# A change to a kernel

A Trainium2 kernel in raw Bass. Each change is traced through the code before it is run; then its result is given, and at the end why.

## The inputs

The reference program's inputs, by name, type and shape:

~~~text
L0_attn_hidden_states: float32 [2, 2048, 256]
L0_attn_Wq: float32 [256, 256]
L0_attn_bq: float32 [256]
L0_attn_Wqa: float32 [256, 16]
L0_attn_bqa: float32 [16]
L0_attn_Wk: float32 [256, 256]
L0_attn_bk: float32 [256]
L0_attn_Wka: float32 [256, 16]
L0_attn_bka: float32 [16]
L0_attn_Wt: float32 [256, 256]
L0_attn_bt: float32 [256]
L0_ffn_norm_weight: float32 [256]
L0_ffn_router_w: float32 [8, 256]
L0_ffn_sw1: float32 [256, 1024]
L0_ffn_sb1: float32 [1024]
L0_ffn_sw2: float32 [1024, 256]
L0_ffn_sb2: float32 [256]
L0_ffn_ew1: float32 [8, 256, 1024]
L0_ffn_eb1: float32 [8, 1024]
L0_ffn_ew2: float32 [8, 1024, 256]
L0_ffn_eb2: float32 [8, 256]
~~~

## The kernel

This version passes the check below. Parts that the changes do not touch are left out, as marked.

~~~python
from contextlib import ExitStack
import numpy as np
import concourse.bass as bass
from concourse import mybir
ALU = mybir.AluOpType
ACT = mybir.ActivationFunctionType
F32 = mybir.dt.float32
F32R = mybir.dt.float32r
BF16 = mybir.dt.bfloat16
I32 = mybir.dt.int32
U32 = mybir.dt.uint32
X = mybir.AxisListType.X
# ... lines 13 to 17 left out
B, S = 2, 2048
T = B * S
NT = T // P
# ... lines 21 to 24 left out
ROWS = {"S": 4, "A": 4, "B": 2, "C": 1}
PATTERN = "BACABBACABACABBACABACACABAC"
NA, NBT, NCT = (PATTERN.count(k) for k in "ABC")
SLOTS = NA + NBT + NCT
# ... lines 29 to 31 left out
SA = 5
SZ = SH - SA
# ... lines 34 to 48 left out
C_CUM = C_RHO + SLOTS * E
# ... lines 50 to 65 left out
def build(nc, x, consts, attn, norm, bt, wpack, b1pack, b2pack, out):
    with ExitStack() as ctx:
# ... lines 68 to 75 left out
        x_sb = sb("x_sb", [P, NT, D])
# ... lines 77 to 101 left out
        slots = sb("slots", [P, SLOTS + 2 * NBT + 4 * NCT])
        eid = sb("eid", [P, SLOTS], I32)
# ... lines 104 to 130 left out
        bcmp = flat[:, 0:(SLOTS + NBT + 2 * NCT) * E].rearrange("p (n e) -> p n e", e=E)
# ... lines 132 to 177 left out
        bk_ = spare[:, 1, 896:1024].rearrange("p (b k h) -> p b k h", b=B, k=KD)
        crow, chi = xin[0:2, 0, 0, 0:D], xin[0:2, 0, 1, 0:D]
        lgT = flat[:, 0:1024].rearrange("p (r n) -> p r n", r=2)
        x_rows = x.rearrange("b (t p) d -> p (b t) d", p=P)
        out_rows = out.rearrange("b (t p) d -> p (b t) d", p=P)
        zs_rows = zs.rearrange("(n p) d -> p n d", p=P)
        ys_rows = ys.rearrange("(k n p) d -> k p n d", k=2, p=P)
        lanes = cst[:, C_LANE:C_LANE + P].rearrange("p (o j) -> p o j", o=1)
        tiles = cst[:, C_TILE:C_TILE + NP].rearrange("p (n o) -> p n o", o=1)
        C_POOL, C_HEAD = 0, D
        C_FOLD, C_SB, C_SUM, C_MAX = 0, 2 * P, 2 * P, 3 * P
        def wide(ap, n):
            return ap.rearrange("p (o n) -> p o n", o=1).to_broadcast([ap.shape[0], P // n, n])
        first_loaded = [sem(f"first_loaded{t}") for t in range(2 * CH)]
        x_loaded = [sem(f"x_loaded{c}") for c in range(NC)]
        cst_loaded, table_loaded, att_loaded, fold_loaded = sem("cst_loaded"), sem("table_loaded"), sem("att_loaded"), sem("fold_loaded")
        nw_loaded, bt_loaded, rw_ready = sem("nw_loaded"), sem("bt_loaded"), sem("rw_ready")
        raw_loaded = [sem("raw_loaded0"), sem("raw_loaded1")]
        b_loaded = [sem("b_loaded0"), sem("b_loaded1")]
        w_hi = [sem("w1_hi"), sem("w2_hi")]
        w_lo = [sem("w1_lo"), sem("w2_lo")]
        xhi_ready, xlo_ready = sem("xhi_ready"), sem("xlo_ready")
        hhi_ready, hlo_ready, rank_read = sem("hhi_ready"), sem("hlo_ready"), sem("rank_read")
        xin_loaded = [sem("xin_loaded0"), sem("xin_loaded1")]
        z_stored = [sem(f"z_stored{i}") for i in range(4)]
        unit_hot_ready, lane_hot_ready, value_hot_ready = sem("unit_hot_ready"), sem("lane_hot_ready"), sem("value_hot_ready")
        found_ps = sem("found_ps")
        y_stored = [sem(f"y_stored{r}") for r in range(4)]
        idx_ready = sem("idx_ready")
        bias_loaded = sem("bias_loaded")
        half_added, bias_added = sem("half_added"), sem("bias_added")
        dve_step, pool_step = sem("dve_step"), sem("pool_step")
        var_ready, rstd_ready, fill_ready = sem("var_ready"), sem("rstd_ready"), sem("fill_ready")
        nmr_ready, xn_even, xn_odd = sem("nmr_ready"), sem("xn_even"), sem("xn_odd")
        xnT_ps, xnT_ready = sem("xnT_ps"), sem("xnT_ready")
        fold_ps, aq_ready = sem("fold_ps"), sem("aq_ready")
        def by_batch(name):
            return [sem(f"{name}{b}") for b in range(B)]
        score_ps, rowmax_ready, rowmaxT_ps = by_batch("score_ps"), by_batch("rowmax_ready"), by_batch("rowmaxT_ps")
        headmax_ready, max_ps, bias_ready = by_batch("headmax_ready"), by_batch("max_ps"), by_batch("bias_ready")
        prob_ready, probT_ps, probT_ready = by_batch("prob_ready"), by_batch("probT_ps"), by_batch("probT_ready")
        pooled_ps, rsum_ready, pooled_div = by_batch("pooled_ps"), by_batch("rsum_ready"), by_batch("pooled_div")
        pooledT_ps, pooled_sb, headed_ps = by_batch("pooledT_ps"), by_batch("pooled_sb"), by_batch("headed_ps")
        gk_ready, key_ps, key_ready = by_batch("gk_ready"), by_batch("key_ps"), by_batch("key_ready")
        mix_ready, m_ps, m_ready, crow_ready = by_batch("mix_ready"), by_batch("m_ps"), by_batch("m_ready"), by_batch("crow_ready")
        proj_ps, x1_ready = sem("proj_ps"), sem("x1_ready")
        var2_ready, zscale_ready = sem("var2_ready"), sem("zscale_ready")
        z_even, z_odd, zT_ps, zT_ready = sem("z_even"), sem("z_odd"), sem("zT_ps"), sem("zT_ready")
        nmr2_ready = sem("nmr2_ready")
        logits_sb, lgT_ps = sem("logits_sb"), sem("lgT_ps")
        logits_ps, el_ready, onehot_ready = sem("logits_ps"), sem("el_ready"), sem("onehot_ready")
        rank_ps, routed = sem("rank_ps"), sem("routed")
        up_ps, hid_ready, down_done, out_done = sem("up_ps"), sem("hid_ready"), sem("down_done"), sem("out_done")
        blkT_ps = sem("blkT_ps")
        combined_half = sem("combined_half")
        token_rows = [sem(f"token_rows{r}") for r in range(RING)]
        combined, out_stored = sem("combined"), sem("out_stored")
        kinds = "S" * SA + PATTERN + "S" * SZ
        NG = len(kinds)
        nrow = [ROWS[k] for k in kinds]
        steps = [4 if k == "C" else 2 * ROWS[k] for k in kinds]
        G0 = [sum(steps[:g]) for g in range(NG + 1)]
        L0 = [sum(2 * r for r in nrow[:g]) for g in range(NG + 1)]
        lows_before = [L0[g] + max(0, j - 2 if kinds[g] == "C" else j) for g in range(NG) for j in range(steps[g])]
        Q0 = [sum(nrow[:g]) for g in range(NG + 1)]
        use = [min(max(g - SA + 1, 0), SLOTS + 1) for g in range(NG)]
        nth = [kinds[:g].count(kinds[g]) for g in range(NG)]
        late_w1 = [g > 0 and kinds[g - 1] + kinds[g] == "CA" for g in range(NG)]
# ... lines 246 to 252 stand in the diff
        by_act = [t for t in range(NT) if t not in by_dve]
        block = ctx.enter_context(nc.Block())
        @block.sync
        def _(sp):
            def load_x(c):
                sp.dma_start(x_sb[:, c * CH:(c + 1) * CH, :],
                             x_rows[:, c * CH:(c + 1) * CH, :]).then_inc(x_loaded[c], 16)
            for t in range(2 * CH):
                sp.dma_start(x_sb[:, t:t + 1, :], x_rows[:, t:t + 1, :]).then_inc(first_loaded[t], 16)
            load_x(2)
            sp.dma_start(cst[:, 0:C_EYE], consts[:, 0:C_EYE]).then_inc(cst_loaded, 16)
            load_x(3)
            sp.dma_start(att[:, 0:A_WQ], attn[:, 0:A_WQ]).then_inc(fold_loaded, 16)
            for c in range(4, NC):
                load_x(c)
            sp.dma_start(att[:, A_WQ:A_ALL], attn[:, A_WQ:A_ALL]).then_inc(att_loaded, 16)
            sp.dma_start(nw[:, :], norm).then_inc(nw_loaded, 16)
            sp.dma_start(cst[:, C_EYE:C_ALL], consts[:, C_EYE:C_ALL]).then_inc(table_loaded, 16)
            sp.dma_start(bt_bc[:, :], bt.to_broadcast([P, D])).then_inc(bt_loaded, 16)
            def matrix(u, h, e):
                if u >= 1:
                    sp.wait_ge(w_lo[h], u)
                src = wpack[e] if isinstance(e, int) else wpack[bass.ds(e, 1)].rearrange("a p n -> (a p) n")
                sp.dma_start(raw[:, h, :], src[:, h * W2:(h + 1) * W2]).then_inc(raw_loaded[h], 16)
            def biases(u, e):
                if isinstance(e, int):
                    one, two = b1pack[e], b2pack[e:e + 1, :]
                else:
                    one, two = b1pack[bass.ds(e, 1)].rearrange("a p n -> (a p) n"), b2pack[bass.ds(e, 1), :]
                sp.dma_start(b1[:, u % 2, :], one).then_inc(b_loaded[u % 2], 16)
                sp.dma_start(b2[:, u % 2, :], two.to_broadcast([P, D])).then_inc(b_loaded[u % 2], 16)
            matrix(0, 0, E)
            matrix(0, 1, E)
            biases(0, E)
            sp.dma_start(b2s[:, :], b2pack[E:E + 1, :].to_broadcast([P, D])).then_inc(bias_loaded, 16)
            for c in range(NC):
                sp.wait_ge(z_even, 2 * (c + 1))
                sp.wait_ge(z_odd, 2 * (c + 1))
                sp.dma_start(zs_rows[:, c * CH:(c + 1) * CH, :],
                             z_sb[:, c * CH:(c + 1) * CH, :]).then_inc(z_stored[c // 2], 16)
            def store_rows(n):
                t = 2 * n
                sp.wait_ge(combined, 2 * n + 2)
                if t >= 4 * SA:
                    sp.wait_ge(out_done, Q0[SA + SLOTS] + t - 4 * SA + 2)
                sp.dma_start(out_rows[:, t:t + 2, :], x_sb[:, t:t + 2, :]).then_inc(out_stored, 16)
            def expert_id(j):
                return sp.value_load(eid[0:1, slot_of[j]:slot_of[j] + 1], min_val=0, max_val=E - 1)
            sp.wait_ge(routed, 1)
            e = expert_id(0)
            matrix(1, 0, e)
            matrix(1, 1, e)
            biases(1, e)
            e = expert_id(1)
            matrix(2, 0, e)
            for j in range(SLOTS):
                g, u = SA + j, j + 1
                matrix(u + 1, 1, e)
                if u + 2 <= SLOTS + 1:
                    after = expert_id(j + 2) if j + 2 < SLOTS else E
                    matrix(u + 2, 0, after)
                sp.wait_ge(out_done, Q0[g])
                biases(u + 1, e)
                e = after
            for r in range(4):
                sp.wait_ge(y_stored[r], 16 * len(range(r, QX, 4)))
            sp.wait_ge(w_lo[1], SLOTS + 2)
# ... lines 320 to 330 left out
        def _(pool):
# ... lines 332 to 346 left out
            def scatter(j, q):
                n = Q0[SA + j] - Q0[SA] + q
                y = unit_of[j] + q
                pool.wait_ge(out_done, Q0[SA + j] + q + 1)
# ... lines 351 to 357 left out
            for j in range(3):
                for q in range(nrow[SA + j]):
                    gather(j, q)
            for j in range(SLOTS):
                if j + 3 < SLOTS:
                    for q in range(nrow[SA + j + 3]):
                        gather(j + 3, q)
                for q in range(nrow[SA + j]):
                    scatter(j, q)
        @block.tensor
        def _(pe):
# ... lines 369 to 503 left out
                mm(psT[:, 1, 0:NT * E], tri_hot[:, 0, :], ones_hot[:], start=True, stop=True)
                mm(psT[:, 1, NT * E:2 * NT * E], tri_hot[:, 1, :], ones_hot[:], start=True, stop=True).then_inc(rank_ps, 1)
            def turn(j):
                pe.wait_ge(xin_loaded[j % 2], 16 * rows_of_side[j])
                if j == 0:
                    pe.wait_ge(idx_ready, 1)
                for q in range(nrow[SA + j]):
                    for k in range(KD):
                        last = nc.tensor.transpose(psT[:, k, q * P:(q + 1) * P], xin[:, j % 2, q, k * P:(k + 1) * P], ident)
                last.then_inc(blkT_ps, 1)
            def find(i):
                pe.wait_ge(lane_hot_ready, i + 1)
                pe.wait_ge(value_hot_ready, i + 1)
                for n in range(PAIRS):
                    last = mm(psT[:, 0, 0:2 * CW], lane_hot[:, i % 2, n, :],
                              value_hot[i % 2][:, n].rearrange("p s c -> p (s c)"),
                              start=(i == 0 and n == 0), stop=(i == NP // PAIRS - 1 and n == PAIRS - 1))
                last.then_inc(found_ps, 1)
            def up_rows(g):
                slot = 2 * use[g] % 4
                pe.wait_ge(w_lo[0], use[g] + 1)
                pe.wait_ge(xlo_ready, g + 1)
                for j in range(2):
                    n = G0[g] + j
                    pe.wait_ge(hid_ready, n - 3)
                    acc = psU[:, n % 4, :]
                    cols = [slice(k * H + j * 512, k * H + (j + 1) * 512) for k in range(KD)]
                    for k in range(KD):
                        mm(acc, xhl[:, k, 0, 0:P], whi[slot][:, cols[k]], start=(k == 0), stop=False)
                        mm(acc, xhl[:, k, 0, 0:P], wlo[slot][:, cols[k]], start=False, stop=False)
                    for k in range(KD):
                        last = mm(acc, xhl[:, k, 1, 0:P], whi[slot][:, cols[k]], start=False, stop=(k == KD - 1))
                    last.then_inc(up_ps, 1)
            def turn_hidden(g):
                for j in range(2):
                    n = G0[g] + 2 + j
                    pe.wait_ge(hid_ready, n - 1)
                    for i in range(4):
                        last = nc.tensor.transpose(psU[:, n % 4, i * P:(i + 1) * P], hid[:, (n - 2) % 4, i * P:(i + 1) * P], ident)
                    last.then_inc(up_ps, 1)
            def up(g, slot, groups=None):
                pe.wait_ge(xhi_ready, g + 1)
                rows, per = nrow[g] * P, 4 // nrow[g]
                for j in groups or range(2 * nrow[g]):
                    n = G0[g] + j
                    if n >= 4:
                        pe.wait_ge(hid_ready, n - 3)
                    for i in range(per):
                        acc = psU[:, n % 4, i * rows:(i + 1) * rows]
                        cols = [slice(k * H + (j * per + i) * P, k * H + (j * per + i + 1) * P) for k in range(KD)]
                        for k in range(KD):
                            mm(acc, whi[slot][:, cols[k]], xhl[:, k, 0, 0:rows], start=(k == 0), stop=False)
                        for k in range(KD):
                            mm(acc, wlo[slot][:, cols[k]], xhl[:, k, 0, 0:rows], start=False, stop=False)
                        if j == 0 and i == 0:
                            pe.wait_ge(xlo_ready, g + 1)
                        for k in range(KD):
                            last = mm(acc, whi[slot][:, cols[k]], xhl[:, k, 1, 0:rows], start=False, stop=(k == KD - 1))
                    last.then_inc(up_ps, 1)
            def down(g, slot):
                rows = nrow[g] * P
                for q in range(nrow[g]):
                    n = Q0[g] + q
                    if n >= 2:
                        pe.wait_ge(out_done, n - 1)
                    acc = psD[:, n % 2, :].rearrange("p (s n) -> p s n", s=2)
                    late = kinds[g] == "S" and g > SA and q == 0
                    if q == nrow[g] - 1 and kinds[g + 1:g + 2] == "C":
# ... lines 572 to 583 stand in the diff
                        if q == 0 and c * rows % 512 == 0:
                            pe.wait_ge(hlo_ready, L0[g] + c * rows // 512 + 1)
                        part = slice(c * rows + q * P, c * rows + (q + 1) * P)
                        return mm(acc[:, 1, :], hlo[:, part], whi[slot][:, c * D:(c + 1) * D], start=False, stop=(c == MH - 1))
                    first = MH - 1 if late else 4 if kinds[g] == "C" else MH
                    early = MH - 2 if late else 4 if kinds[g] == "C" else 0
                    for c in range(first):
                        high(c)
                    if q == nrow[g] - 1 and kinds[g + 1:g + 2] == "C":
                        turn_hidden(g + 1)
                    for c in range(early):
                        rest(c)
                    for c in range(first, MH):
                        high(c)
                    for c in range(early, MH):
                        last = rest(c)
                    last.then_inc(down_done, 1)
                    if g == 0 and q == 2:
                        ranks()
                    if g == FIND:
                        find(1 + q)
                    if g == FIND + 1 and q < 2:
                        find(6 + q)
            pe.wait_ge(fill_ready, 1)
            for _ in range(18):
                mm(psU[:, 3, 0:256], flat[:, 0:P], flat[:, 0:256], start=True, stop=True)
            pe.wait_ge(cst_loaded, 16)
            for q in range(4):
                turn_rows(q)
            fold_query()
            for q in range(4, 8):
                turn_rows(q)
            score(0, 0)
            busy(psU[:, 3, 0:256], 1)
            turn_max(0, 0)
            turn_rows(8)
            spread_max(0, 0)
            turn_rows(9)
            turn_rows(10)
            turn_probs(0, 0)
            turn_rows(11)
            pool_rows(0, 0)
            busy(psU[:, 3, 0:256], 1)
            turn_pooled(0, 0)
            project_pooled(0, 0)
            turn_rows(12)
            turn_rows(13)
            fold_key(0)
            turn_rows(14)
            score(0, 1)
            turn_rows(15)
            turn_max(0, 1)
            busy(psU[:, 3, 0:256], 1)
            spread_max(0, 1)
            score(1, 0)
            turn_probs(0, 1)
            turn_max(1, 0)
            pool_rows(0, 1)
            spread_max(1, 0)
            pe.wait_ge(xnT_ready, NT // 2)
            busy(psT[:, 0, 0:256], 1)
            turn_pooled(0, 1)
            turn_probs(1, 0)
            project_pooled(0, 1)
            pool_rows(1, 0)
            mix(0)
            turn_pooled(1, 0)
            project(0)
# ... lines 652 to 708 left out
            for g in range(NG):
                u = use[g]
                if kinds[g] != "C":
                    pe.wait_ge(w_lo[0], u + 1)
                    up(g, 2 * u % 4, range(4, 8) if g == 0 else None)
                if 0 <= g + 1 - SA < SLOTS:
                    turn(g + 1 - SA)
# ... lines 716 to 722 left out
        def _(act):
# ... lines 724 to 767 left out
            def turned_hi(g):
                rows = nrow[g] * P
                if kinds[g] == "S":
                    if g:
                        act.wait_ge(up_ps, G0[g])
                    else:
                        act.wait_ge(z_stored[0], 32)
                    for k in range(KD):
                        last = nc.scalar.activation(xhl[:, k, 0, :], xT[:, nth[g], k, :], copy)
                else:
                    act.wait_ge(blkT_ps, g - SA + 1)
                    for k in range(KD):
                        last = nc.scalar.activation(xhl[:, k, 0, 0:rows], psT[:, k, 0:rows], copy, scale=nw[:, k:k + 1])
                last.then_inc(xhi_ready, 1)
            def rows_outs(first, end):
                for q in range(first, end):
                    rows_out(q)
            def z_outs(first, end):
                for q in range(first, end):
                    z_out(q)
            normalise_odd(0)
            rows_outs(0, 4)
            normalise_odd(1)
            rows_outs(4, 8)
            normalise_odd(2)
            rows_out(8)
            exponentials(0, 0)
            rows_out(9)
            probs_out(0, 0)
            rows_outs(10, 12)
            pooled_out(0, 0)
            normalise_odd(3)
            rows_outs(12, 16)
            exponentials(0, 1)
            probs_out(0, 1)
            split_hi(0, 0, 0)
            pooled_out(0, 1)
            exponentials(1, 0)
            probs_out(1, 0)
            pooled_out(1, 0)
            mix_out(0)
            split_hi(1, 0, 1)
            exponentials(1, 1)
            z_rows_odd(0)
            probs_out(1, 1)
            act.wait_ge(nw_loaded, 16)
            z_out(0)
            z_out(1)
            pooled_out(1, 1)
            z_out(2)
            mix_out(1)
            z_out(3)
            z_rows_odd(1)
            z_outs(4, 8)
            z_rows_odd(2)
            turned_hi(0)
            z_outs(8, 10)
            def evict(g, j):
                u, rows, per = use[g], nrow[g] * P, 4 // nrow[g]
                n = G0[g] + j
                act.wait_ge(up_ps, n + 1)
                if n >= 4:
                    act.wait_ge(hlo_ready, lows_before[n - 4] + 1)
                if kinds[g] == "C" and j < 2:
                    nc.scalar.activation(hid[:, n % 4, :], psU[:, n % 4, :], copy).then_inc(hid_ready, 1)
                    return
                for i in range(per):
                    m = (j - 2 if kinds[g] == "C" else j) * per + i
# ... lines 836 to 842 stand in the diff
            def hidden(g):
                act.wait_ge(b_loaded[use[g] % 2], 32 * (use[g] // 2 + 1))
                for j in range(steps[g]):
                    evict(g, j)
            act.wait_ge(b_loaded[0], 32)
            act.wait_ge(z_stored[1], 32)
            act.wait_ge(z_stored[2], 32)
            evict(0, 0)
            z_out(10)
            evict(0, 1)
            z_out(11)
            logits_out(0)
            evict(0, 2)
            z_outs(12, 14)
            evict(0, 3)
            z_outs(14, 16)
            logits_out(1)
            def row_values(i):
                act.wait_ge(unit_hot_ready, i + 1)
                nc.scalar.activation(value_hot[i % 2][:, :, 0, :], unit_hot[i % 2][:], copy,
                                     scale=cst[:, C_ROW:C_ROW + 1]).then_inc(value_hot_ready, 1)
            for r in range(2):
                act.wait_ge(lgT_ps, r + 1)
                nc.scalar.activation(
                    pr[:, r * 16:(r + 1) * 16, :].rearrange("p (g i) e -> p i g e", g=4),
                    psT[:, r, :].rearrange("p (i g e) -> p i g e", i=4, g=4)[:, :, :, 0:E],
                    ACT.Exp, scale=-1.0).then_inc(el_ready, 1)
            act.wait_ge(z_stored[3], 32)
            for j in range(4, 8):
                evict(0, j)
            for g in range(NG):
                if g:
                    hidden(g)
                if g == FIND:
                    row_values(2)
                if g + 1 < NG:
                    turned_hi(g + 1)
                if g == FIND:
                    row_values(3)
                    row_values(4)
                    row_values(5)
                if g == FIND - 1:
                    row_values(0)
                    row_values(1)
                if g == FIND + 1:
                    row_values(6)
                    row_values(7)
                    act.wait_ge(found_ps, NP // PAIRS)
                if g == 0:
                    act.wait_ge(rank_ps, 1)
                    nc.scalar.activation(posm[:], psT[:, 1, 0:NT * E].rearrange("p (t e) -> p e t", e=E), copy)
                    nc.scalar.activation(tot[:], psT[:, 1, NT * E:2 * NT * E].rearrange("p (t e) -> p e t", e=E),
                                         copy).then_inc(rank_read, 1)
                if g + 1 < NG and use[g + 1] > use[g]:
                    u = use[g + 1]
                    if g == SA - 1:
                        split_hi(0, u, 2 * u % 4)
                        act.wait_ge(xlo_ready, RING)
                    else:
                        act.wait_ge(down_done, Q0[g])
                    split_hi(1, u, (2 * u + 1) % 4)
                    if u + 1 <= SLOTS + 1 and not late_w1[g + 1]:
                        act.wait_ge(up_ps, G0[g + 1])
                        split_hi(0, u + 1, 2 * (u + 1) % 4)
        @block.vector
        def _(dve):
            count = [0]
            def link(ins):
# ... lines 911 to 1045 left out
            def turned_lo(g):
                dve.wait_ge(xhi_ready, g + 1)
                rows = nrow[g] * P
                for k in range(KD):
                    if kinds[g] == "S":
                        last = V.tensor_tensor(xhl[:, k, 1, :], xT[:, nth[g], k, :], xhl[:, k, 0, :].bitcast(F32), ALU.subtract)
                    else:
                        last = V.scalar_tensor_tensor(xhl[:, k, 1, 0:rows], psT[:, k, 0:rows], nw[:, k:k + 1],
                                                      xhl[:, k, 0, 0:rows].bitcast(F32), ALU.mult, ALU.subtract)
# ... lines 1055 to 1065 left out
            folded_query()
            first_moments(2)
            helpers()
            row_max(0, 0)
            offsets(2)
            normalise_even(16, 20)
            head_max(0, 0)
            normalise_even(20, 24)
            softmax_bias(0, 0)
            stats_of(6)
            first_moments(3)
            reciprocal_sum(0, 0)
            offsets(3)
            normalise_even(24, 28)
            add_groups(0, 0)
            normalise_even(28, 32)
            dve.wait_ge(table_loaded, 16)
            pooled_query(0)
            folded_key(0)
            row_max(0, 1)
            head_max(0, 1)
            softmax_bias(0, 1)
            row_max(1, 0)
            head_max(1, 0)
            reciprocal_sum(0, 1)
            softmax_bias(1, 0)
            add_groups(0, 1)
            pooled_key(0)
            reciprocal_sum(1, 0)
            dve.wait_ge(bt_loaded, 16)
            bias_row(0)
            add_groups(1, 0)
            first_lo(0, 0)
            pooled_query(1)
            add_rows(0)
            folded_key(1)
            add_rows(1)
            add_rows(2)
            row_max(1, 1)
            head_max(1, 1)
            second_moments(0)
            add_rows(4)
            softmax_bias(1, 1)
            z_rows_even(0)
            add_rows(5)
            add_rows(6)
            reciprocal_sum(1, 1)
            V.tensor_copy(rwT.rearrange("p k n -> p (k n)"), rw_in).then_inc(rw_ready, 1)
            first_lo(0, 1)
            add_groups(1, 1)
            pooled_key(1)
            second_moments(1)
            bias_row(1)
            z_rows_even(1)
            first_lo(1, 0)
            add_rows(8)
            add_rows(9)
            first_lo(1, 1)
            add_rows(10)
            second_moments(2)
            add_rows(12)
            z_rows_even(2)
            add_rows(13)
            add_rows(14)
            second_moments(3)
            turned_lo(0)
            z_rows_even(3)
            def low(g, j):
# ... lines 1134 to 1142 stand in the diff
                                ALU.subtract).then_inc(hlo_ready, 1)
            def lows(g, first, end):
                for j in range(first, end):
                    low(g, j)
            def hidden(g):
                if late_w1[g]:
                    low(g, 0)
                    whole_half(use[g] + 1, 0)
                    lows(g, 1, 3)
                    whole_half(use[g] + 1, 1)
                    lows(g, 3, 8)
                else:
                    lows(g, 0, 2 * nrow[g])
            def whole_half(u, n):
                half = slice(n * W2 // 2, (n + 1) * W2 // 2)
                slot = 2 * u % 4
                dve.wait_ge(raw_loaded[0], 16 * (u + 1))
                V.tensor_copy(whi[slot][:, half], raw[:, 0, half]).then_inc(w_hi[0], 1)
                half_lo(0, u, n)
            def out_rows_of(g, q):
                n, u = Q0[g] + q, use[g]
                acc = psD[:, n % 2, :].rearrange("p (s n) -> p s n", s=2)
                if kinds[g] == "S":
                    row = x_sb[:, 4 * nth[g] + q, :]
                    if g > SA:
                        dve.wait_ge(bias_added, NT)
                    dve.wait_ge(down_done, n + 1)
                    V.tensor_tensor(row, acc[:, 0, :], row, ALU.add).then_inc(half_added, 1)
                else:
                    y = n - Q0[SA]
                    row = yo[:, y % 4, :]
                    dve.wait_ge(b_loaded[u % 2], 32 * (u // 2 + 1))
                    dve.wait_ge(down_done, n + 1)
                    if y >= 4:
                        dve.wait_ge(y_stored[y % 4], 16 * (y // 4))
                    V.tensor_tensor(row, acc[:, 0, :], b2[:, u % 2, :], ALU.add).then_inc(half_added, 1)
                dve.wait_ge(half_added, n + 1)
                V.tensor_tensor(row, acc[:, 1, :], row, ALU.add).then_inc(out_done, 1)
            def half_lo(h, u, n):
                half = slice(n * W2 // 2, (n + 1) * W2 // 2)
                slot = (2 * u + h) % 4
                dve.wait_ge(w_hi[h], 2 * u + n + 1)
                last = V.tensor_tensor(wlo[slot][:, half], raw[:, h, half], whi[slot][:, half].bitcast(F32), ALU.subtract)
                if n:
                    last.then_inc(w_lo[h], 1)
            def finish(g):
                u = use[g] + 1
                fresh = g + 1 < NG and use[g + 1] == u
                ahead = fresh and u + 1 <= SLOTS + 1 and not late_w1[g + 1]
                if g + 1 < NG:
                    turned_lo(g + 1)
                if nrow[g] == 4:
                    if g == SA - 1:
                        half_lo(0, u, 0)
                        half_lo(0, u, 1)
                    out_rows_of(g, 0)
                    if fresh:
                        half_lo(1, u, 0)
                    out_rows_of(g, 1)
                    if fresh:
                        half_lo(1, u, 1)
                    out_rows_of(g, 2)
                    if ahead:
                        half_lo(0, u + 1, 0)
                        half_lo(0, u + 1, 1)
                    if kinds[g + 1] != "C":
                        out_rows_of(g, 3)
                    if kinds[g] == "A" and kinds[g + 1] != "C":
                        shared_bias(nth[g])
                else:
                    half_lo(1, u, 0)
                    half_lo(1, u, 1)
                    for q in range(nrow[g]):
# ... lines 1216 to 1219 left out
            def shared_bias(i):
                if i == 0:
                    dve.wait_ge(bias_loaded, 16)
                    dve.wait_ge(out_done, 4 * SA)
# ... lines 1224 to 1237 left out
            lows(0, 0, 4)
# ... lines 1239 to 1242 left out
            lows(0, 4, 8)
# ... lines 1244 to 1305 left out
            def experts_of_slots():
                rho = cst[:, C_RHO:C_RHO + SLOTS * E].rearrange("p (n e) -> p n e", e=E)
                first = 0
                for row, skip in ((0, 0), (1, NA), (2, NA + NBT)):
                    n = SLOTS - skip
# ... lines 1311 to 1315 left out
                four, two, one = slots[:, 0:SLOTS], slots[:, SLOTS:SLOTS + nB], slots[:, SLOTS + nB:SLOTS + nB + nC]
                more, most = slots[:, SLOTS + nB + nC:SLOTS + 2 * nB + nC], slots[:, SLOTS + 2 * nB + nC:SLOTS + 2 * nB + 2 * nC]
# ... lines 1318 to 1324 left out
                link(V.tensor_scalar(four, four, float(E - 1), None, ALU.min))
                V.tensor_copy(eid[:], four).then_inc(routed, 1)
            def lane_and_unit():
                whole = pos[:].rearrange("p k t -> p (k t)")
                units, rest = part[:, 0, :], part[:, 1, :]
                V.tensor_scalar(units, whole, 7, None, ALU.logical_shift_right)
                link(V.tensor_scalar(rest, whole, P - 1, None, ALU.bitwise_and))
                V.tensor_copy(place[:, 0, :], units)
                link(V.tensor_copy(place[:, 1, :], rest))
            def hot(i):
                pair = slice(i * PAIRS, (i + 1) * PAIRS)
                unit, lane = (place[:, s, pair].rearrange("p (n o) -> p n o", o=1) for s in range(2))
                if i >= 2:
                    dve.wait_ge(found_ps, i - 1)
                V.tensor_tensor(unit_hot[i % 2][:], lanes[:, :, 0:CW].to_broadcast([P, PAIRS, CW]),
                                unit.to_broadcast([P, PAIRS, CW]), ALU.is_equal).then_inc(unit_hot_ready, 1)
                V.tensor_tensor(lane_hot[:, i % 2], lanes.to_broadcast([P, PAIRS, P]),
                                lane.to_broadcast([P, PAIRS, P]), ALU.is_equal)
                dve.wait_ge(unit_hot_ready, i + 1)
                V.tensor_tensor(value_hot[i % 2][:, :, 1, :], unit_hot[i % 2][:],
                                tiles[:, pair].to_broadcast([P, PAIRS, CW]), ALU.mult).then_inc(lane_hot_ready, 1)
            def rows_of_slots():
                dve.wait_ge(found_ps, NP // PAIRS)
                row, tile = psT[:, 0, 0:CW], psT[:, 0, CW:2 * CW]
                V.tensor_copy(found[:, 0, :], row)
                link(V.tensor_scalar(found[:, 1, :], row, 0.0, float(2 * T + 1), ALU.is_equal, ALU.mult))
                link(V.scalar_tensor_tensor(found[:, 2, :], tile, float(P), found[:, 0, :], ALU.mult, ALU.add))
                V.scalar_tensor_tensor(dst[:], found[:, 2, :], -1.0, found[:, 1, :], ALU.add, ALU.add).then_inc(idx_ready, 1)
                dve.wait_ge(idx_ready, 1)
                V.tensor_scalar(src[:], dst[:], T - 1, None, ALU.bitwise_and).then_inc(idx_ready, 1)
            counts()
            out_rows_of(0, 2)
            out_rows_of(0, 3)
            low(1, 0)
            places()
            lows(1, 1, 4)
            experts_of_slots()
            lows(1, 4, 8)
            whole_positions()
            out_rows_of(1, 0)
            own_positions()
            out_rows_of(1, 1)
            lane_and_unit()
            turned_lo(2)
            out_rows_of(1, 2)
            hot(0)
            out_rows_of(1, 3)
            hot(1)
            hidden(2)
            for q in range(4):
                hot(2 + q)
                out_rows_of(2, q)
                if q == 0:
                    turned_lo(3)
            lows(3, 0, 4)
            hot(6)
            lows(3, 4, 8)
            out_rows_of(3, 0)
            hot(7)
            out_rows_of(3, 1)
            turned_lo(4)
            out_rows_of(3, 2)
            out_rows_of(3, 3)
            rows_of_slots()
            for g in range(4, SA + SLOTS):
                hidden(g)
                if kinds[g] == "C":
                    out_rows_of(g - 1, 3)
                    shared_bias(nth[g - 1])
                finish(g)
            def combine(n, summed):
                r = n % RING
                dve.wait_ge(token_rows[r], 32 * (n // RING + 1))
                dve.wait_ge(out_done, Q0[SA + SLOTS] + max(0, 2 * n + 2 - 4 * SA) if summed else 4 * SA)
                for k in range(2):
                    for i in range(2):
                        t = 2 * n + i
                        if k:
                            dve.wait_ge(combined_half, t + 1)
                        V.scalar_tensor_tensor(x_sb[:, t, :], ring[r][:, k, i, :], top[:, 6 + k, t:t + 1], x_sb[:, t, :],
# ... lines 1405 to 1418 stand in the diff
    c = np.zeros((P, C_ALL), np.float32)
    p = np.arange(P)
    c[:, C_ID:C_ID + P] = np.eye(P)
    c[:, C_TRI:C_TRI + P] = p[:, None] < p[None, :]
    c[:, C_ONE:C_ONE + P] = 1
    c[:, C_EYE:C_EYE + KD * D] = np.eye(D).reshape(KD, P, D).transpose(1, 0, 2).reshape(P, KD * D)
    feature = np.arange(KD)[None, :, None] * P + p[:, None, None]
    c[:, C_HM:C_HM + KD * NH] = (feature // (D // NH) == np.arange(NH)).reshape(P, KD * NH)
    c[:, C_IOTA:C_IOTA + NT * E] = np.tile(np.arange(E), NT)
    c[:, C_SCAN:C_SCAN + E * NT] = np.tile(np.arange(NT) > 0, E)
    c[:, C_THR:C_THR + E * MAXU] = np.tile(np.arange(MAXU) * P, E)
    first = np.concatenate([np.arange(NA) * 4 * P, ROW_B + np.arange(NBT) * 2 * P, ROW_C + np.arange(NCT) * P])
    c[:, C_RHO:C_RHO + SLOTS * E] = np.repeat(first, E)
    c[:, C_CUM:C_CUM + 3 * E] = np.tile(np.arange(E) > 0, 3)
    c[:, C_LANE:C_LANE + P] = np.arange(P)
    c[:, C_TILE:C_TILE + NP] = np.arange(NP)
    c[:, C_ROW] = p + 1
    c[1, C_HILO] = -1
    return c
def rows_first(m):
    return np.ascontiguousarray(m.reshape(KD, P, -1).transpose(1, 0, 2).reshape(P, -1))
def kernel(**inputs):
    import concourse.bacc as bacc
    from concourse.bass_utils import run_bass_kernel_spmd
    a = {k: np.asarray(v) for k, v in inputs.items()}
    A, F = "L0_attn_", "L0_ffn_"
    heads = lambda m: np.concatenate([m, np.zeros((D, 32 - NH), np.float32)], 1)
    head_bias = lambda v: np.concatenate([v, np.zeros(32 - NH, np.float32)] * 4)[:, None]
    attn = np.concatenate([
        rows_first(a[A + "Wq"].T), rows_first(heads(a[A + "Wqa"])), rows_first(heads(a[A + "Wka"])),
        rows_first(a[A + "bq"]), rows_first(a[A + "bk"]),
        rows_first(np.concatenate([a[F + "router_w"].T, np.zeros((D, 32 - E), np.float32)], 1)), head_bias(a[A + "bqa"]), head_bias(a[A + "bka"]),
        rows_first(a[A + "Wq"]), rows_first(a[A + "Wk"]), rows_first(a[A + "Wt"]), rows_first(a[A + "Wk"].T)], 1)
    w1 = np.concatenate([a[F + "ew1"], a[F + "sw1"][None]])
    w2 = np.concatenate([a[F + "ew2"], a[F + "sw2"][None]])
    w1 = w1.reshape(E + 1, KD, P, H).transpose(0, 2, 1, 3).reshape(E + 1, P, W2)
    w2 = w2.reshape(E + 1, MH, P, D).transpose(0, 2, 1, 3).reshape(E + 1, P, W2)
    arrays = {
        "x": a[A + "hidden_states"],
        "consts": constants(),
        "attn": attn,
        "norm": rows_first(a[F + "norm_weight"]),
        "bt": a[A + "bt"][None],
        "wpack": np.concatenate([w1, w2], 2),
        "b1pack": np.concatenate([a[F + "eb1"], a[F + "sb1"][None]]).reshape(E + 1, MH, P).transpose(0, 2, 1),
        "b2pack": np.concatenate([a[F + "eb2"], a[F + "sb2"][None]]),
    }
    nc = bacc.Bacc("TRN2", target_bir_lowering=False, num_devices=1)
    feeds, args = {}, []
    for name, v in arrays.items():
        v = np.ascontiguousarray(v)
        feeds["in_" + name] = v
        args.append(nc.dram_tensor("in_" + name, v.shape, mybir.dt.from_np(v.dtype), kind="ExternalInput").ap())
    out = nc.dram_tensor("out", (B, S, D), F32, kind="ExternalOutput").ap()
    build(nc, *args, out)
    return run_bass_kernel_spmd(nc, [feeds], core_ids=[0]).results[0]["out"]
~~~

## The check

Each version is built for the chip and then run in the instruction-level simulator with its race detector on. The run must end, and the outputs must be finite and agree with the reference within bounds. A version can fail by a data race, a semaphore race, a deadlock, NaN or inf, wrong values, a read of memory that it has not written, or a refusal by the build. The simulator fills memory that was never written with NaN and refuses most reads of bytes that still belong to an earlier tile.

## Change 1, to the kernel above

~~~diff
--- before.py
+++ after.py
@@ -246,7 +246,8 @@
         slot_of = [nth[g] + {"A": 0, "B": NA, "C": NA + NBT}[kinds[g]] for g in range(SA, SA + SLOTS)]
         unit_of = [{"A": 4 * nth[g], "B": 4 * NA + 2 * nth[g], "C": 4 * NA + 2 * NBT + nth[g]}[kinds[g]]
                    for g in range(SA, SA + SLOTS)]
-        casts = [4 + sum(2 * nrow[f] for f in range(g) if kinds[f] in "BC") for g in range(NG)]
+        high_by_dve = [j < 4 if g == 0 else kinds[g] in "BC" or (g >= SA + SLOTS and j % 4 == 3) for g in range(NG) for j in range(2 * nrow[g])]
+        casts = [sum(high_by_dve[:i + 1]) for i in range(L0[NG - 1] + 2 * nrow[-1])]
         QX = Q0[SA + SLOTS] - Q0[SA]
         rows_of_side = [sum(nrow[SA + i] for i in range(j + 1) if i % 2 == j % 2) for j in range(SLOTS)]
         by_dve = [t for a, z in GRP for t in range(a, z) if t % 2 == 0 or (z <= 16 and t == z - 1)]
@@ -572,12 +573,11 @@
                         up_rows(g + 1)
                     def high(c):
                         if q == 0 and c * rows % 512 == 0:
-                            if g == 0 and c < 4:
-                                pe.wait_ge(hhi_ready, c + 1)
-                            elif nrow[g] == 4:
-                                pe.wait_ge(hid_ready, G0[g] + c + 1)
+                            j = c * rows // 512
+                            if high_by_dve[L0[g] + j]:
+                                pe.wait_ge(hhi_ready, casts[L0[g] + j])
                             else:
-                                pe.wait_ge(hhi_ready, casts[g] + c * rows // 512 + 1)
+                                pe.wait_ge(hid_ready, G0[g] + j + 1)
                         part = slice(c * rows + q * P, c * rows + (q + 1) * P)
                         mm(acc, hhi[:, part], wpair[slot][:, :, c * D:(c + 1) * D], start=(c == 0), stop=False)
                     def rest(c):
@@ -836,7 +836,7 @@
                     acc = psU[:, n % 4, i * rows:(i + 1) * rows]
                     last = nc.scalar.activation(hid[:, n % 4, i * rows:(i + 1) * rows], acc, ACT.Relu,
                                                 bias=b1[:, u % 2, m:m + 1])
-                    if rows == 512 and (g or j >= 4):
+                    if rows == 512 and not high_by_dve[L0[g] + j]:
                         last = nc.scalar.activation(hhi[:, j * 512:(j + 1) * 512], acc, ACT.Relu,
                                                     bias=b1[:, u % 2, m:m + 1])
                 last.then_inc(hid_ready, 1)
@@ -1134,9 +1134,9 @@
                 n = G0[g] + (j + 2 if kinds[g] == "C" else j)
                 part = slice(j * 512, (j + 1) * 512)
                 dve.wait_ge(hid_ready, n + 1)
-                if nrow[g] < 4 or (g == 0 and j < 4):
+                if high_by_dve[L0[g] + j]:
                     V.tensor_copy(hhi[:, part], hid[:, n % 4, :]).then_inc(hhi_ready, 1)
-                    dve.wait_ge(hhi_ready, (casts[g] if g else 0) + j + 1)
+                    dve.wait_ge(hhi_ready, casts[L0[g] + j])
                     if kinds[g] == "C":
                         dve.wait_ge(down_done, Q0[g])
                 V.tensor_tensor(hlo[:, part], hid[:, n % 4, :], hhi[:, part].bitcast(F32),
@@ -1405,14 +1405,19 @@
                                                ALU.mult, ALU.add).then_inc(combined if k else combined_half, 1)
             done = 0
             for g in range(SA + SLOTS, NG):
-                hidden(g)
+                lows(g, 0, 2)
+                combine(done, 2 * done + 2 <= 4 * nth[g])
+                lows(g, 2, 5)
+                combine(done + 1, 2 * done + 4 <= 4 * nth[g])
+                lows(g, 5, 8)
+                done += 2
                 if g + 1 < NG:
                     turned_lo(g + 1)
                 for q in range(4):
                     if 2 * done > 4 * nth[g] + q:
                         dve.wait_ge(combined, 4 * nth[g] + q + 1)
                     out_rows_of(g, q)
-                    while done < NT // 2 and done < 2 * (4 * (g - SA - SLOTS) + q + 1):
+                    if done < NT // 2:
                         combine(done, 2 * done + 2 <= 4 * nth[g] + q + 1)
                         done += 1
 def constants():
~~~

### Trace

1. The hunks in order.
- Hunk 1 replaces `casts` (per group) with flat lists `high_by_dve` and `casts`, indexed `L0[g] + j`.
- Hunk 2 rewrites the waits in `high` on `hhi_ready` and `hid_ready`.
- Hunk 3 changes which parts of `hhi` ACT writes in `evict`.
- Hunk 4 changes which parts DVE writes in `low`, and its self-wait.
- Hunk 5 replaces `hidden(g)` in the tail groups by three `lows` calls with two `combine` calls between them. The `while` becomes one `combine` per q. It touches `x_sb`, `combined`, `combined_half`, `out_done` and `token_rows`.

2. Numbers. `PATTERN` has 12 A, 8 B and 7 C, so SLOTS = 27 and the slot rows are 48+16+7 = 71. SA = 5. SH is left out; NT = 32 tiles in fours gives eight S groups, so SZ = 3 and the tail is g = 32, 33, 34 with nth 5, 6, 7. Q0[5] = 20, Q0[32] = 91, Q0[33] = 95, Q0[34] = 99. L0[32] = 40 + 142 = 182.

3. Hunk 1: do the new counts match the increments? For g = 0 the list gives True for j 0..3, so casts are 1..4. B and C groups add 2·16 + 2·7 = 46, making 50 before the tail. In g = 32, j = 3 is index 185 with casts 51, and j = 7 gives 52. Then 53, 54, 55 and 56 follow. The list length is L0[34] + 8, which is the whole range, so no index overflows. The conditional parses as `(j < 4) if g == 0 else (... or ...)`. For B and C the inclusive sum equals the old `casts[g] + j + 1`. DVE calls `low` in group and j order, so the n-th increment of `hhi_ready` is the n-th True entry. The printed counts agree.

4. Hunk 2, by shape. With rows 512, c = 0..7 gives j = c. With 256, c = 0, 2, 4, 6 gives j = 0..3. With 128, c = 0, 4 gives j = 0, 1. Each stays inside its group. In the tail, `high(3)` waits `hhi_ready` 51 and the others wait `hid_ready`, G0[g] + j + 1. In those others ACT writes `hhi` last and that instruction carries the increment. The waits and the writers use the same predicate.

5. Hunks 3 and 4: can DVE overwrite `hhi` part 3 while PE still reads it for the previous group? `low` does `dve.wait_ge(hid_ready, n + 1)`. That increment follows `act.wait_ge(up_ps, n + 1)`, raised by `up(g)`. PE matmuls complete in program order, so `down(g-1)` is complete if it was issued before `up(g)`. The printed part of the g loop opens with `up`, and its tail is left out. ACT's writes to `hhi` rested on the same wait, and `low` adds one more link to that chain. The `hlo` subtract reads `hhi` after `dve.wait_ge(hhi_ready, casts[L0[g] + j])`. The ring slot `hid[:, n % 4, :]` is freed by `hlo_ready`, after both DVE reads. The bitcast to F32 and the `tensor_copy` into `hhi` are already used for B groups. Nothing is left open here.

6. Hunk 5: deadlock? `late_w1` is true only for a "CA" pair, so `hidden(32)` would have run plain lows anyway. `combine(0)` now sits before `lows(32, 2, 5)` and waits `token_rows[0]`. The last scatter waits `out_done` of slot groups only, which `finish(31)` produces before the loop. The pool's later gather lines are left out, so their waits cannot be quoted. No printed wait makes token row 0 depend on the tail. Inside `down` with late order, PE runs `high(7)` after `rest(5)`. DVE reaches `low(g, 7)` without needing PE's `down`. No cycle appears in the printed lines.

7. Does `combine(0)`, moved before `out_rows_of(32, 0)`, miss the `bias_added` wait? `shared_bias` is called on DVE long before, and later self-waits on `half_added` and `out_done` values in `finish(31)` come after it on the strictly FIFO queue. `combine(0)` also waits `out_done` ≥ 91. Its rows are settled.

8. The schedule of `combine`, by hand.
- g = 32: combines 0 and 1 (2 ≤ 20, 4 ≤ 20, summed), then 2, 3, 4, 5 for q = 0..3. done = 6.
- g = 33: combines 6 and 7, then 8, 9, 10, 11. Combine 10 waits 91 + 2 = 93 and 11 waits 95, both already reached by g = 32's rows 20..23. done = 12.
- g = 34, 4·nth = 28: combine 12 waits 91 + 6 = 97, combine 13 (28 ≤ 28) waits 99. Group 33 brings `out_done` to 99. done = 14.

9. g = 34, q = 0: is the mixed pair safe? The guard `2 * done > 4 * nth[g] + q` is 28 > 28, false. `out_rows_of(34, 0)` has n = 99 and row `x_sb[:, 28, :]`. It waits `half_added` ≥ 100, then issues `V.tensor_tensor(row, acc[:, 1, :], row, ALU.add).then_inc(out_done, 1)`, taking `out_done` to 100. Next comes `combine(14, 30 <= 29)`, so summed is False. Its waits are `token_rows[r]` and `out_done` ≥ 4·SA = 20. Its first instruction, k = 0, i = 0, reads and writes `x_sb[:, 28, :]`.

10. Does anything order that read after the final add of row 28? `half_added` ≥ 100 covers only the first add. `out_done` ≥ 20 was met ages ago. The `combined_half` wait stands only under `if k:`, so it comes after. `token_rows` counts DMA loads, which no printed line ties to row 28. The Trainium skill, on the Vector engine, states that the drain between DVE ops does not make a same-engine read-after-write safe and that a semaphore (or an intervening op) is needed. Here the two ops are adjacent. The code elsewhere guards just such pairs, with `half_added`, `combined_half` and `link`.

11. Did the old order have the same pair? There the mixed case was g = 33, q = 2: row 26 written, then `combine(12)`, then `combine(13, 28 <= 27)` on rows 26 and 27. `combine(12)` stood between, and its `dve.wait_ge(combined_half, 26)` waited on an instruction issued after the row 26 write on a FIFO engine. The new one-per-q pace puts the half-summed pair directly behind its row's write, with no such wait between.

12. The rest of g = 34. q = 1: 30 > 29, waits `combined` ≥ 30, so row 29 is added after its combine. `combine(15)` takes rows 30 and 31 before their output. q = 2 and q = 3 wait `combined` 31 and 32. Those rows are ordered, and the stores wait both `combined` and `out_done`. Row 28 alone is open.

13. Weighing. The counts, waits and buffers of the casts agree, and no cycle shows. The fault is row 28 in the last group: the write by the second add and the read by `combine(14)` are ordered by no semaphore, on every schedule. Numerically a simulator executing in order might still be right, but the race detector is expected to report this pair first.

Verdict before the run: it fails with a data race (chance of passing: 9 in 100).

### Result

The version failed with a data race.

~~~text
RaceCondition: Single-core race (core 0)
READ(x_sb) without proper synchronization with prior op WRITE(x_sb) which is DVE instruction #1116, but this READ is only synchronized with DVE instructions through #1115.
Prior Instruction I-10109 : DVE TensorTensor wait:S[half_added]>=100 out=[dt.float32@x_sb_set+7168:[[8192, 128], [1, 256]]] in=[dt.float32@psD_set+768:[[1024, 128], [1, 256]], dt.float32@x_sb_set+7168:[[8192, 128], [1, 256]]] op=AluOpType.add  update:S[out_done]++1
Current Instruction I-10112 : DVE TensorScalarPtr wait:S[out_done]>=20 out=[dt.float32@x_sb_set+7168:[[8192, 128], [1, 256]]] in=[dt.float32@xT_set+2048:[[8192, 128], [1, 256]], dt.float32@top_set+220:[[256, 128], [1, 1]], dt.float32@x_sb_set+7168:[[8192, 128], [1, 256]]] op0=AluOpType.mult reverse0=False op1=AluOpType.add reverse1=False apply_transpose=False is_tensor_scalar_addr=False is_scalar_tensor_tensor=True is_tensor_tensor_scan=False negate_second_output=False  update:S[combined_half]++1
~~~

## Trying a fix

Steps 9 and 10 found it: I-10109, DVE #1116, is row 28's final add, raising `out_done` to 100; I-10112 is `combine(14, False)`, waiting only for 20, and `half_added` 100 covers #1115. The mixed pair needs a wait for `out_done` 100; no other printed pair does.

~~~diff
--- before.py
+++ after.py
@@ -1419,4 +1419,6 @@
                     out_rows_of(g, q)
                     if done < NT // 2:
+                        if 2 * done == 4 * nth[g] + q:
+                            dve.wait_ge(out_done, Q0[g] + q + 1)
                         combine(done, 2 * done + 2 <= 4 * nth[g] + q + 1)
                         done += 1
~~~

The condition holds once, at g = 34, q = 0, done = 14, and waits for Q0[34] + 1 = 100, the count that row 28's final add brings. That add is already issued on DVE, so no cycle arises. Row 29 is still combined first and its output waits `combined` 30; rows 30 and 31 follow alike, and stores wait both counters. What remains is a fault after this point in left-out lines, which looks unlikely. Chance of passing: 92 in 100.

The patched version passed the check.

The pass confirms that one wait for 100 ends the reported race; the patched version was not run on a chip. It cures the fault without extra order: 100 is row 28's own count, and only `combine(14)` and the work behind it on DVE now wait for that write to land. The two `combine` calls between the `lows` need no guard, since 4·nth[g] is even. Hunks 1 to 4 passed only with the rest.

## Why change 1 failed

Between the two, some wait must reach the write of the row that is read next or a later compute instruction of the same engine, or an explicit drain must stand. `combine` has one boolean for a pair of rows, so it cannot express a pair of which only one is summed; then its lower wait alone leaves the summed row open. The rule comes from the code, which orders dependent DVE accesses by semaphore. Before, another `combine` with a `combined_half` wait stood between write and read.

The Trainium skill reports stale reads measured on the Vector engine for a [P, 1] scalar operand and for a copy of a tile's tail; here a whole row is reread from its start, so harm on a chip is possible but not settled; not run.

The trace in hindsight. The forecast was right, and by the reported cause. Steps 9 and 10 decided it, and step 11 correctly explains why the older order was clean.

A recount finds a false statement in step 4: in the tail not only `high(3)` waits `hhi_ready`. `high(7)` does too, since `j % 4 == 3` holds for j = 7; in group 32 it waits 52, the count step 3 gives. The slip does not touch the verdict.

The patched version settles the doubts on the cast counts (steps 3 to 5) and on a cycle (step 6) for the simulator only, since it keeps hunks 1 to 4 and the order of calls in hunk 5. Step 5 rested on the unprinted end of the PE group loop, step 6 on unprinted gather waits, step 7 on the unprinted body of `shared_bias` and on an `out_done` self-wait in `finish(31)` that no printed line shows. Step 13's remark on numerically right values is a guess; not run.

To carry over. When a loop's pace changes so that accumulations into shared rows interleave differently, list for each call which rows of its pair were just written on the same engine. Check that its wait value, or another wait passed between the two, reaches that write or a later compute instruction of that engine, or that an explicit drain stands between them, above all where a boolean chooses between two waits and a pair can be half done.
